# A change to a kernel

A Trainium2 kernel in raw Bass for eight cores. Each change is traced through the code before it is run; then its result is given, and at the end why.

## The inputs

From the reference program:

~~~python
kernel_name = 'mk_hybrid_d1_jaxref_r8_1bf10c'
~~~

The reference program's inputs, by name, type and shape, before any split over the cores:

~~~text
L0_attn_a_x: float32 [4, 1024, 128]
L0_attn_a_W_kv: float32 [128, 32]
L0_attn_a_g_kv: float32 [32]
L0_attn_a_W_kdec: float32 [32, 128]
L0_attn_a_W_vdec: float32 [32, 128]
L0_attn_a_W_q: float32 [128, 64]
L0_attn_a_W_qdec: float32 [64, 128]
L0_attn_a_W_krope: float32 [128, 512]
L0_attn_a_W_qrope: float32 [64, 512]
L0_attn_a_W_o: float32 [128, 128]
L0_attn_b_time_decay: float32 [128]
L0_attn_b_time_first: float32 [128]
L0_attn_b_time_mix: float32 [128]
L0_attn_b_Wk: float32 [128, 128]
L0_attn_b_Wv: float32 [128, 128]
L0_attn_b_Wr: float32 [128, 128]
L0_attn_b_Wo: float32 [128, 128]
L0_ffn_W1: float32 [512, 128]
L0_ffn_b1: float32 [512]
L0_ffn_W2: float32 [128, 512]
L0_ffn_b2: float32 [128]
~~~

## The kernel

This version passes the check below. Parts that the changes do not touch are left out, as marked.

~~~python
import numpy as np
from concourse import mybir
from contextlib import ExitStack
F32 = mybir.dt.float32
F32R = mybir.dt.float32r
BF16 = mybir.dt.bfloat16
ALU = mybir.AluOpType
ACT = mybir.ActivationFunctionType
AX = mybir.AxisListType
NCORES, NBATCH = 8, 4
PER_BATCH = NCORES // NBATCH
P = 128
T, C = 1024, 128
NB = T // P
H = T // 2
HB = H // P
Q = 256
QB = Q // P
NCHUNK = T // Q
NHEAD, HD, ROPE = 16, 8, 32
QR, KVR = 64, 32
G, HG = 4, 4
GW = HG * HD
SCALE = float(1.0 / np.sqrt(np.float32(HD + ROPE)))
RMS_EPS, LN_EPS = 1e-6, 1e-5
NEVER = -3.0e38
HIDDEN = -1.0e30
# ... lines 28 to 33 stand in the diff
VROW = NHEAD * VS + VW - VS + 1
# ... lines 35 to 41 stand in the diff
GROUPS = list(range(G - 1, -1, -1))
STAGES = [(c, g) for c in range(NCHUNK) for g in GROUPS]
NSTAGE = len(STAGES)
STEPS = [(s, j, p) for s, (c, g) in enumerate(STAGES) for j in range(QB * (c + 1)) for p in range(HG // 2)]
NSTEP = len(STEPS)
FIRST_STEP = [STEPS.index((s, 0, 0)) for s in range(NSTAGE)] + [NSTEP]
PIECES = [(s, h, i, k) for s, (c, g) in enumerate(STAGES) for h in range(HG)
          for i in range(QB * c, QB * (c + 1)) for k in range(i // HB + 1)]
NPIECE = len(PIECES)
PIECE_END = [max(n for n, x in enumerate(PIECES) if x[0] == s) + 1 for s in range(NSTAGE)]
# ... lines 52 to 58 stand in the diff
    for name, w in widths.items():
        at[name] = slice(start, start + w)
# ... lines 61 to 69 stand in the diff
JOBS = dict(
    ln=dict(ln=0, ln_apply=3), turn=dict(turn=0, turned=1),
    qT=dict(qT=0, qT_copy=1), kv=dict(kv=0, kv_mean=1), kvT=dict(kv_scale=0, kvT=1, kvT_copy=2),
    content=dict(content=0, content_high=1, content_low=2), v=dict(v=0, v_copy=1), out=dict(out=0, normalise=2),
    heads=dict(heads=0, heads_copy=1), project=dict(project=0, project_add=2),
# ... lines 75 to 90 left out
def rows(u):
    return [("raw", u), ("swapped", u)]
def products(u):
    return [("raw_mul", u), ("swapped_mul", u)]
def make_order():
    at = {n: [] for n in range(NSTEP)}
    def put(n, *tasks):
        for task in tasks:
            for job, behind in jobs_of(task):
                at[min(n + behind, NSTEP - 1)].append(job)
    order = []
    done, turned, split = 0, -1, -1
    def pieces_to(n):
        nonlocal done, turned, split
        while done < min(n, NPIECE):
            order.append(("piece", done))
            done += 1
# ... lines 108 to 142 stand in the diff
        put(end + 3, ("out", s))
        if s % G == G - 1:
# ... lines 145 to 150 stand in the diff
        for tasks, long in ((ffn(u, 1), FFN_STEPS), (rwkv(u), RWKV_STEPS)):
            for task, behind in tasks:
                put(n + behind, task)
# ... lines 154 to 168 stand in the diff
    order += [("gelu_table",)] + straight(ffn(2, 1)[:2]) + [("mlp", 2, 1), ("ffn_out", 2, 1), ("mlp", 1, 2), ("ffn_add", 2, 1)]
    order += straight(rwkv(2)[:4]) + [("rr", 2), ("tanh", 2), ("ffn_out", 1, 2), *straight(rwkv(2)[4:5]), ("ratio", 2), ("ffn_add", 1, 2),
# ... lines 171 to 173 left out
    for job in order:
# ... lines 175 to 179 left out
        else:
# ... lines 181 to 187 stand in the diff
    where, had, before = {}, [0] * NSHARED, None
    holds, open_ = [None] * NSHARED, range(NSHARED)
    last_use = [-1] * NSHARED
    order, emitted = [], set()
    def emit(job):
        nonlocal open_, before
        if job in emitted:
            return
        if job[0] in READ_BY:
# ... lines 197 to 207 left out
            where[job] = (bank, had[bank])
# ... lines 209 to 215 stand in the diff
        order.append(job)
        emitted.add(job)
    for job in jobs:
# ... lines 219 to 225 left out
def ln_rows(name):
    if name.startswith("pro"):
        k = int(name[-1])
# ... lines 229 to 235 stand in the diff
        def sem(name):
            return ctx.enter_context(nc.semaphore(name))
        def under(*buffers):
            with ExitStack() as place:
                return [place.enter_context(nc.sbuf_tensor(name, shape, F32))[:] for name, *shape in buffers]
        hid, xf_even, xf_odd, kmin, ek, kv, w12_sb, above, below, w_own, w_former, wk0, wk, er, mixed = under(
            ("hid", P, NF, H), ("xf_even", P, H), ("xf_odd", P, Q), ("kmin", P, H), ("ek", P, H), ("kv", P, H), ("w12_sb", P, 2, FF),
            ("above", P, FF), ("below", P, FF), ("w_own", P, 3 * C), ("w_former", P, 3 * C),
            ("wk0", P, Q), ("wk", P, Q), ("er", P, Q), ("mixed", P, Q))
        xf = [xf_even, xf_odd]
        w1, w2 = w12_sb[:, 0, :], w12_sb[:, 1, :]
        q_stack = [sb("q0", [P, NHEAD, H], F32R), sb("q1", [P, NHEAD, H], F32R)]
        k_stack = [sb(f"k{i}", [P, NHEAD, H], F32R) for i in range(2)]
# ... lines 249 to 254 stand in the diff
        flag = consts[:, CONST_AT["flag"]]
        ident_b = sb("ident_b", [P, P], BF16)
        future_rows = sb("future_rows", [P, P], BF16)
        future_strip = sb("future_strip", [P, H])
# ... lines 259 to 263 left out
        w_qrope = w_early[Q0:P, EARLY_AT["w_qrope"]]
# ... lines 265 to 268 left out
        xn = sb("xn", [P, HB, C])
        stats = sb("stats", [P, HB, 6])
        mv = sb("mv", [P, HB, 2])
# ... lines 272 to 288 stand in the diff
        m_high = sb("m_high", [2 * HG * QB, P], F32R)
        m_parts = [sb(f"m_parts{i}", [2 * HG * QB, P], F32R) for i in range(2)]
# ... lines 291 to 303 left out
        b1_col = w_late[:, LATE_AT["b1"]]
# ... lines 305 to 312 stand in the diff
        b_ps = [bank(f"b_ps{i}") for i in range(B_RING)]
        acc = bank("acc")
# ... lines 315 to 323 stand in the diff
        pool_set = sem("pool_set")
        full_ = [sem(f"full{i}") for i in range(NSHARED)]
        read_ = [sem(f"read{i}") for i in range(NSHARED)]
        ln_step = sem("ln_step")
        rstd_ready = sem("rstd_ready")
# ... lines 329 to 335 stand in the diff
        col_step, mix_ready, abs_ready = sem("col_step"), sem("mix_ready"), sem("abs_ready")
        scale_step, tern_step = sem("scale_step"), sem("tern_step")
        edge_moved, exp_done = sem("edge_moved"), sem("exp_done")
        state_set, scanned = sem("state_set"), sem("scanned")
        wk0_ready, wk_ready, num_ready, sig_ready = sem("wk0_ready"), sem("wk_ready"), sem("num_ready"), sem("sig_ready")
        rec_ready, gated, mixed_ready = sem("rec_ready"), sem("gated"), sem("mixed_ready")
        stored = sem("stored")
        def full(eng, *use):
            b, n = WHERE[use]
            eng.wait_ge(full_[b], n)
            return shared[b]
        def read(eng, *use):
            b, n = WHERE[use]
            eng.wait_ge(read_[b], n)
# ... lines 350 to 356 stand in the diff
                eng.wait_ge(x_in[int(kind[-1])], 16)
# ... lines 358 to 361 left out
            elif kind.startswith("rwkv"):
                read(eng, "ffn_out", int(u), 1)
# ... lines 364 to 370 stand in the diff
            def take(*use):
                b, n = WHERE[use]
                if n == BEFORE[b] + 1 and b >= PAIRS:
                    pe.wait_ge(probs_ready, NSTEP)
                elif n == BEFORE[b] + 1 and b >= SHARED:
                    pe.wait_ge(max_done, NPIECE)
                elif n > 1:
                    pe.wait_ge(read_[b], n - 1)
                return shared[b]
            def give(ins, *use):
                ins.then_inc(full_[WHERE[use][0]], 1)
# ... lines 382 to 391 left out
                give(nc.tensor.matmul(ps[Q0:P, :], w_q, xT[k], start=True, stop=True), "qT", k)
# ... lines 393 to 410 left out
                give(nc.tensor.matmul(ps[:, :], w, qkvT[k][rows, :], start=True, stop=True), "content", k, x_)
            def values_of(k):
                read(pe, "kvT", k)
                ps = take("v", k)
                for i in range(HB):
                    ins = nc.tensor.matmul(ps[:, i * P:(i + 1) * P], qkvT[k][0:KVR, i * P:(i + 1) * P], w_vdec,
                                           start=True, stop=True)
                give(ins, "v", k)
# ... lines 419 to 440 stand in the diff
                    pe.wait_ge(read_[SHARED + n], BEFORE[SHARED + n])
# ... lines 442 to 449 left out
                give(nc.tensor.transpose(ps[0:2 * HG * QB, 0:P], joined[:, s % 2, :], ident), "maximum", s)
            def step(n):
                s, j, p = STEPS[n]
                c, g = STAGES[s]
                if n == FIRST_STEP[s]:
                    pe.wait_ge(m_in[s % 2], 16 * QB * (s // 2 + 1))
                if n >= B_RING:
                    pe.wait_ge(probs_ready, n - B_RING + 1)
                elif BEFORE[PAIRS + n] > 0:
                    pe.wait_ge(read_[PAIRS + n], BEFORE[PAIRS + n])
                ps = b_ps[n % B_RING]
                diagonal = j - QB * c
                for hh in range(2):
                    h = HG * g + 2 * p + hh
                    ins = nc.tensor.matmul(ps[:, hh * Q:(hh + 1) * Q], k_stack[j // HB][0:NROW, h, j % HB * P:(j % HB + 1) * P],
                                           q_stack[c * Q // H][0:NROW, h, c * Q % H:c * Q % H + Q], start=(hh == 0 or diagonal < 0), stop=diagonal < 0)
                if diagonal >= 0:
                    blocks = ps[:, :].rearrange("p (h q) -> p h q", h=2)[:, :, diagonal * P:(diagonal + 1) * P]
                    ins = nc.tensor.matmul(blocks, ident_b[:], future_rows[:].unsqueeze(1).broadcast_to([P, 2, P]),
                                           start=False, stop=True)
                ins.then_inc(b_full, 1)
# ... lines 471 to 547 left out
            for kind, *at in ORDER:
# ... lines 549 to 560 left out
                elif kind == "v":
# ... lines 562 to 567 stand in the diff
                    piece(*at)
# ... lines 569 to 591 left out
        def _(act):
            def turn(name):
                n = ln_rows(name).stop - ln_rows(name).start
# ... lines 595 to 600 stand in the diff
                    if n >= 2:
                        full(act, "hidden", *FFNS[n - 2], NF - 1)
                    freed(nc.scalar.activation(xf[n % 2][:, 0:W], ps[:, 0:W], ACT.Copy), "turn", name)
                else:
# ... lines 605 to 608 left out
                    else:
                        last = xw[u - 1][:, widths[u - 1]:widths[u - 1] + 1]
                        read(act, "turn", f"rwkv_{u - 1}")
                        nc.scalar.activation(xw[u][:, 0:1], last, ACT.Copy,
                                             scale=flag if u == 1 else 1.0).then_inc(edge_moved, 1)
# ... lines 614 to 616 left out
            def take_kv(k):
                ps = full(act, "kvT", k)
# ... lines 619 to 626 stand in the diff
                    act.wait_ge(pool_set, 4)
                ps = full(act, "v", k)
                dst = v_all[:, k * HB:(k + 1) * HB, 0:NHEAD * VS].rearrange("p i (h d) -> p i h d", d=VS)[:, :, :, 0:HD]
                src = ps[:, :].rearrange("p (i h d) -> p i h d", i=HB, d=HD)
                for i in range(HB):
# ... lines 632 to 649 stand in the diff
                src, dst = b_ps[n % B_RING], probs[:, n % P_RING, :]
                if j == QB * c + 1:
                    src = src[:, :].rearrange("p (h q) -> p h q", h=2)[:, :, P:Q]
                    dst = dst.rearrange("p (h q) -> p h q", h=2)[:, :, P:Q]
                else:
                    src = src[:, :]
                nc.scalar.activation(dst, src, ACT.Exp, scale=SCALE).then_inc(probs_ready, 1)
# ... lines 657 to 691 left out
            def rates():
                act.wait_ge(late_in, 16)
                nc.scalar.activation(rate[:], w_late[:, LATE_AT["decay"]], ACT.Exp).then_inc(col_step, 1)
                act.wait_ge(col_step, 1)
# ... lines 696 to 703 stand in the diff
            for kind, *at in ORDER:
# ... lines 705 to 712 left out
                elif kind == "v_copy":
# ... lines 714 to 720 stand in the diff
                elif kind == "acc":
# ... lines 722 to 733 left out
        def _(dve):
# ... lines 735 to 748 left out
            def apply(name):
# ... lines 750 to 758 left out
                ins.then_inc(ln_step, 1)
            def latent_kv(k):
                ps = full(dve, "kv", k)
                if k > 0:
# ... lines 763 to 771 stand in the diff
                dve.wait_ge(kv_power, k + 1)
# ... lines 773 to 802 stand in the diff
                width = min(P * (i + 1), H * (kh + 1)) - kh * H
# ... lines 804 to 884 left out
            def ratio(u):
                W = widths[u]
                dve.wait_ge(scanned, 2 * u + 2)
                nc.vector.scalar_tensor_tensor(num, kv[:, 0:W], first_w[:, 0:1], skv[u][:, 0:W], ALU.mult, ALU.add).then_inc(num_ready, 1)
# ... lines 889 to 891 left out
                dve.wait_ge(gated, u)
# ... lines 893 to 909 stand in the diff
                    scale_kv(*at)
# ... lines 911 to 914 left out
                elif kind == "swapped_mul":
# ... lines 916 to 923 stand in the diff
                    join(*at)
# ... lines 925 to 948 left out
        def _(pool):
# ... lines 950 to 954 left out
            def kv_root(half):
# ... lines 956 to 965 stand in the diff
                nc.gpsimd.tensor_scalar(unmix[:], mix_col, -1.0, 1.0, ALU.mult, ALU.add).then_inc(mix_ready, 1)
                pool.wait_ge(mix_ready, 1)
                w = w_late[:, LATE_AT["wk"].start:LATE_AT["wr"].stop]
                nc.gpsimd.tensor_scalar(w_own, w, mix_col, None, ALU.mult).then_inc(mix_ready, 1)
                nc.gpsimd.tensor_scalar(w_former, w, unmix[:, 0:1], None, ALU.mult).then_inc(mix_ready, 1)
# ... lines 971 to 974 left out
                    def step(k, ins):
                        ins.then_inc(tern_step, 1)
                        pool.wait_ge(tern_step, 5 * m + k)
# ... lines 978 to 989 left out
            def gate(u):
                read(pool, "rr", u)
                nc.gpsimd.tensor_scalar(er, er, 0.5, 0.5, ALU.mult, ALU.add).then_inc(sig_ready, 1)
                pool.wait_ge(sig_ready, u)
                pool.wait_ge(num_ready, u)
                nc.gpsimd.tensor_tensor(num, num, er, ALU.mult).then_inc(gated, 1)
            def flag_rows():
                for half in range(2):
                    pool.dma_start(k_stack[half][FLAG_ROW:NROW, :, :], k_rows[:, half].bitcast(F32R)).then_inc(rows_in, 16)
                    row = q_stack[half][FLAG_ROW:FLAG_ROW + 1, :, :]
                    pool.dma_start(row, q_row[:, half].bitcast(F32R)).then_inc(rows_in, 16)
            nc.gpsimd.memset(ones[:], 1.0).then_inc(pool_set, 1)
            nc.gpsimd.memset(half_neg[:], -0.5).then_inc(pool_set, 1)
            nc.gpsimd.memset(eps_col[:], K_EPS).then_inc(pool_set, 1)
            nc.gpsimd.memset(v_all[:], 1.0).then_inc(pool_set, 1)
            pool.wait_ge(pool_set, 3)
            for kind, *at in ORDER:
# ... lines 1007 to 1010 left out
                elif kind == "kv_mean":
# ... lines 1012 to 1017 stand in the diff
                    ternary()
                elif kind == "scan" and at[0] > 0:
                    weight_sum(*at)
                elif kind == "ratio":
# ... lines 1022 to 1042 stand in the diff
                for i in range(QB):
                    at = c * Q % H + i * P
# ... lines 1045 to 1050 stand in the diff
            def store(u):
                start, n = UNITS[u]
                read(sp, "ffn_out", u, 2)
# ... lines 1054 to 1067 stand in the diff
                    store(*at)
            sp.wait_ge(stored, 16 * 2)
def rope_tables(first):
    inv_freq = 1.0 / 10000.0 ** (np.arange(0, ROPE, 2, dtype=np.float32) / ROPE)
    freqs = np.outer(np.arange(T, dtype=np.float32), inv_freq)
    emb = np.concatenate([freqs, freqs], -1).astype(np.float32)
# ... lines 1074 to 1084 stand in the diff
    less = np.full((2, NHEAD, H), -1.0)
    return np.stack([hide, less, less]).astype(np.float32), np.stack([suffix, prefix])[None].astype(np.float32)
def at_rows(a, start):
    blank = lambda n: np.zeros((n, a.shape[1]), a.dtype)
    return np.concatenate([blank(start), a, blank(P - start - a.shape[0])], 0)
def by_number(w, d, heads):
    return w.reshape(w.shape[0], -1, heads, d).transpose(0, 1, 3, 2).reshape(w.shape)
# ... lines 1092 to 1094 left out
def kernel(L0_attn_a_x, L0_attn_a_W_kv, L0_attn_a_g_kv, L0_attn_a_W_kdec, L0_attn_a_W_vdec, L0_attn_a_W_q, L0_attn_a_W_qdec,
# ... lines 1096 to 1098 left out
    import concourse.bacc as bacc
    from concourse.bass_utils import run_bass_kernel_spmd
# ... lines 1101 to 1107 stand in the diff
                            host(L0_attn_a_W_o)], 1)
    late = np.concatenate([host(w).T for w in (L0_attn_b_Wk, L0_attn_b_Wv, L0_attn_b_Wr, L0_attn_b_Wo)]
# ... lines 1110 to 1114 left out
    same = {"early": np.ascontiguousarray(early), "late": np.ascontiguousarray(late),
            "w12": np.ascontiguousarray(np.stack([w1, w2], 1))}
    in_maps = []
    for core in range(NCORES):
        b, half = divmod(core, PER_BATCH)
        first = half == 0
# ... lines 1121 to 1129 stand in the diff
    r = run_bass_kernel_spmd(nc, in_maps, core_ids=list(range(NCORES)))
    y = np.empty((NBATCH, T, C), np.float32)
    for core in range(NCORES):
        b, half = divmod(core, PER_BATCH)
        y[b, half * H:(half + 1) * H] = r.results[core]["out"].transpose(1, 0, 2).reshape(H, C)
    return y
~~~

## The check

Each version is built for the chip and then run in the instruction-level simulator with its race detector on. The run must end, and the outputs must be finite and agree with the reference within bounds. A version can fail by a data race, a semaphore race, a deadlock, NaN or inf, wrong values, a read of memory that it has not written, or a refusal by the build. The simulator fills memory that was never written with NaN and refuses most reads of bytes that still belong to an earlier tile.

## Change 1, to the kernel above

~~~diff
--- before.py
+++ after.py
@@ -28,6 +28,8 @@
 Q_LOW, K_HIGH, Q_HIGH, K_LOW = range(4)
 HIGH, LOW = (Q_HIGH, K_HIGH), (Q_LOW, K_LOW)
 NTERM = 3 * (HD + ROPE)
+PICK_AT = (2, 0), (1, 3)
+N_PICK = (4 * HG + 2) * ROPE
 FLAG_ROW, M_ROW, NROW = NTERM, NTERM + 1, NTERM + 3
 VS = HD + 1
 VW = 32
@@ -35,7 +37,9 @@
 FF = 4 * C
 NF = FF // P
 K_CLAMP, K_EPS = 60.0, 1e-16
-SHARED, A_RING, B_RING, P_RING, T_RING = 3, 2, 2, 6, 3
+SHARED, A_RING, B_RING, P_RING = 3, 2, 2, 6
+NUNIT, MOVED = 4 * G, 2 * G
+ACT_HEADS = 3
 PAIRS = SHARED + A_RING
 NSHARED = PAIRS + B_RING
 Q0 = P - QR
@@ -52,7 +56,7 @@
 UNITS = [(0, HB), (HB, QB), (HB + QB, QB)]
 RW = P + P // 2
 EARLY = dict(w_kv=KVR, w_q=QR, w_dec=P, w_vdec=P, w_qrope=G * RW, w_krope=G * RW, w_o=C)
-CONST = dict(ident=P, future=P, future_t=P, low_mask=1, flag=1, g=1)
+CONST = dict(ident=P, future_t=P, low_mask=1, flag=1, g=1)
 LATE = dict(wk=C, wv=C, wr=C, wo=C, b1=NF, decay=1, first=1, mix=1, b2=C)
 def columns(widths):
     at, start = {}, 0
@@ -61,9 +65,10 @@
         start += w
     return at, start
 EARLY_AT, N_EARLY = columns(EARLY)
+N_FIRST = EARLY_AT["w_qrope"].start
 CONST_AT, N_CONST = columns(CONST)
 LATE_AT, N_LATE = columns(LATE)
-NPLACE = 6
+NTERMS = 3
 LEAD = 12
 TURN_BEHIND = 2
 SPLIT_BEHIND = 2
@@ -108,35 +113,40 @@
             if done in PIECE_END:
                 order.append(("join", PIECE_END.index(done)))
             if done >= PIECE_END[turned + 1] + TURN_BEHIND or done == NPIECE:
-                turned += 1
-                order.append(("maximum", turned))
+                settle("maximum")
             if split < turned and (done >= PIECE_END[split + 1] + TURN_BEHIND + SPLIT_BEHIND or done == NPIECE):
-                split += 1
-                order.append(("split", split))
+                settle("split")
+    def settle(kind):
+        nonlocal turned, split
+        if kind == "maximum" and turned + 1 < NSTAGE and done >= PIECE_END[turned + 1]:
+            turned += 1
+            order.append(("maximum", turned))
+        elif kind == "split" and split < turned:
+            split += 1
+            order.append(("split", split))
+    def tick(t, *early):
+        out = rows(t) if t < NUNIT and t not in early else []
+        if t > 0:
+            out += [("high", t - 1), ("low", t - 1)]
+        if t < NUNIT:
+            out += products(t)
+        for u in early:
+            out += rows(u) if u > t else []
+        if 0 < t <= MOVED:
+            for h in range(HG):
+                out += [("restack", t - 1, h), ("stacked", t - 1, h)]
+        elif t > MOVED:
+            out.append(("fill", t - 1))
+        return out
     order += straight([(("ln", "pro0"), 0)]) + [
-        ("flag_rows",), ("turn", "pro0"), ("turned", "pro0"), ("qT", 0), ("kv", 0), ("qT_copy", 0), ("kv_mean", 0),
-        *rows(0), *rows(1), *products(0), ("kv_scale", 0), ("kvT", 0), *products(1), ("high", 0), ("low", 0), ("kvT_copy", 0),
-        *rows(2), ("content", 0, 0), ("content", 0, 1), ("content_high", 0, 0), ("high", 1), ("low", 1), ("fill", 0),
-        ("content_high", 0, 1), *products(2), ("content_low", 0, 0), ("content_low", 0, 1), *rows(3),
-        *rows(4), ("masks",), ("v", 0), ("v_copy", 0), ("ln", "pro1")]
-    between = {3: [("ln_apply", "pro1")], 4: [("turn", "pro1"), ("turned", "pro1")], 5: [("qT", 1), ("kv", 1), ("qT_copy", 1), ("kv_mean", 1)],
-               7: [("kv_scale", 1), ("kvT", 1), ("kvT_copy", 1)], 8: [("content", 1, 0), ("content_high", 1, 0)],
-               9: [("content_low", 1, 0), ("content", 1, 1), ("content_high", 1, 1)], 10: [("content_low", 1, 1), ("v", 1), ("v_copy", 1)],
-               11: [("content_fill", 1)]}
-    for u in range(3, 16):
-        order += products(u) + [("high", u - 1), ("low", u - 2)]
-        if u % 2:
-            order.append(("fill", u // 2 - 1))
-        if u == 4:
-            order.append(("content_fill", 0))
-        order += between.get(u, [])
-        if u == 12:
-            order.append(("maxima",))
-        if u + 2 < 16:
-            order += rows(u + 2)
-        if u >= 13:
-            pieces_to(4 * (u - 12))
-    order += [("high", 15), ("low", 14), ("low", 15), ("fill", 7), ("setup",)]
+        ("flag_rows",), ("turn", "pro0"), ("turned", "pro0"), ("kv", 0), ("kv_mean", 0), ("qT", 0), ("qT_copy", 0),
+        *rows(0), ("raw_mul", 0), ("kv_scale", 0), ("kvT", 0), ("swapped_mul", 0), ("kvT_copy", 0), *rows(1),
+        ("content", 0, 1), ("content", 0, 0), ("content_high", 0, 1), ("content_high", 0, 0), ("content_low", 0, 1),
+        ("content_low", 0, 0), ("content_fill",), *tick(1, 1, 2), ("maxima",), *tick(2, 2, 3), ("v", 0), ("v_copy", 0)]
+    pieces_to(PIECE_END[0] // 2)
+    order += tick(3, 3)
+    pieces_to(PIECE_END[0])
+    order.append(("pairs",))
     for s, (c, g) in enumerate(STAGES[:-1]):
         end = FIRST_STEP[s + 1]
         put(end + 2, ("acc", s))
@@ -145,6 +155,8 @@
             put(end + 6, ("heads", c))
             put(end + 8, ("project", c))
     n = FIRST_STEP[8] + 2
+    put(n - 12, ("late_load",))
+    put(n - 2, ("rates",))
     put(n, ("ternary_load",), ("mix_weights",))
     put(n + 6, ("ternary",))
     for u, n in ((0, FIRST_STEP[8] + 24), (1, FIRST_STEP[12] + 12)):
@@ -154,15 +166,44 @@
             n += long
     for task, behind in ffn(1, 2)[:2]:
         put(n - 1 + behind, task)
-    for n, (s, j, p) in enumerate(STEPS):
+    half_one = {
+        2: ([("ln", "pro1")], []),
+        3: ([("ln_apply", "pro1")], [("turn", "pro1"), ("turned", "pro1"), ("kv", 1), ("kv_mean", 1), ("qT", 1), ("qT_copy", 1)]),
+        4: ([("kv_scale", 1), ("kvT", 1), ("kvT_copy", 1)],
+            [("content", 1, 1), ("content_high", 1, 1), ("content_low", 1, 1), ("content", 1, 0), ("content_high", 1, 0), ("content_low", 1, 0)]),
+        5: ([("v", 1), ("v_copy", 1)], [])}
+    for t in range(2 * (G + 2), NUNIT + 1):
+        at[FIRST_STEP[G] + 1 + 5 * (t - 2 * (G + 2))] += tick(t)
+    def step(n):
+        order.extend(at[n])
+        order.append(("step", n))
+        if n % 2 == 1 and n > 1:
+            order.append(("values", (n - 3) // 2))
+    for k in range(2, G + 2):
+        s = k - 2
+        begin, end = half_one[k]
+        settle("maximum")
+        order += tick(2 * k)
+        settle("split")
+        order += begin
+        pieces_to(PIECE_END[s] + HG)
+        order += tick(2 * k + 1)
+        if k == 2:
+            order.append(("setup",))
+        for n in range(FIRST_STEP[s], FIRST_STEP[s + 1]):
+            step(n)
+            pieces_to(min(PIECE_END[s] + HG + 2 * (n - FIRST_STEP[s] + 1), PIECE_END[s + 1]))
+        order += end
+    settle("maximum")
+    pieces_to(PIECE_END[G] + HG)
+    settle("split")
+    for n in range(FIRST_STEP[G], NSTEP):
+        s = STEPS[n][0]
         steps = FIRST_STEP[s + 1] - FIRST_STEP[s]
         local = n - FIRST_STEP[s]
         more = PIECE_END[s + 1] - PIECE_END[s] if s + 1 < NSTAGE else 0
-        pieces_to(PIECE_END[s] + LEAD + more * local // steps)
-        order += at[n]
-        order.append(("step", n))
-        if n % 2 == 1 and n > 1:
-            order.append(("values", (n - 3) // 2))
+        pieces_to(min(PIECE_END[s] + LEAD + more * local // steps, done + 3 if s == G else NPIECE))
+        step(n)
     last = NSTAGE - 1
     order += [("values", NSTEP // 2 - 1), ("steps_done",)]
     order += straight([((kind, at_), 0) for kind, at_ in (("acc", last), ("out", last), ("heads", NCHUNK - 1), ("project", NCHUNK - 1))])
@@ -181,7 +222,7 @@
             spread.append(job)
     return spread
 READ_BY = dict(
-    raw="raw_mul", swapped="swapped_mul", turn="turned", qT="qT_copy", kv="kv_mean", kvT="kvT_copy", content="content_low",
+    raw="raw_mul", swapped="swapped_mul", restack="stacked", turn="turned", qT="qT_copy", kv="kv_mean", kvT="kvT_copy", content="content_low",
     v="v_copy", maximum="split", out="normalise", heads="heads_copy", project="project_add", abs_sum="scales", hidden="gelu",
     ffn_out="ffn_add", rk="clamp", rv="kv_mul", rr="tanh", rwkv_out="rwkv_add")
 def place(jobs):
@@ -209,7 +250,7 @@
             holds[bank], last_use[bank] = job, len(order)
         elif job[0] == "maxima":
             open_, before = [*range(SHARED), *range(PAIRS, NSHARED)], list(had)
-        elif job[0] == "setup":
+        elif job[0] == "pairs":
             open_, before[PAIRS:] = range(SHARED), had[PAIRS:]
         elif job[0] == "steps_done":
             open_ = range(NSHARED)
@@ -229,7 +270,7 @@
         return slice(k * HB, (k + 1) * HB)
     start, n = UNITS[int(name[-1])]
     return slice(start, start + n)
-def build_program(nc, x, rope_table, k_rows, q_row, const, early, late, w12, out):
+def build_program(nc, x, rope_table, k_rows, q_row, const, future, head_picks, early, late, w12, out):
     with ExitStack() as ctx:
         def sb(name, shape, dt=F32):
             return ctx.enter_context(nc.sbuf_tensor(name, shape, dt))
@@ -249,6 +290,9 @@
         table = sb("table", [P, 2, T])
         consts = sb("consts", [P, N_CONST])
         w_early = sb("w_early", [P, N_EARLY])
+        (picks,) = under(("picks", P, N_PICK))
+        with nc.sbuf_tensor("pick", [P, N_PICK], F32R) as place:
+            pick = place[:]
         w_late = sb("w_late", [P, N_LATE])
         ident = consts[:, CONST_AT["ident"]]
         low_mask = consts[0:2 * HG * QB, CONST_AT["low_mask"]]
@@ -272,17 +316,17 @@
         var_eps = sb("var_eps", [P, HB])
         rstd = sb("rstd", [P, HB])
         half_neg = sb("half_neg", [P, HB])
-        oT, heads, headsT = under(("oT", P, Q), ("heads", P, QB, C), ("headsT", P, Q))
-        prefix_xT = sb("prefix_xT", [P, H])
+        oT, heads, headsT = (sb(n, [P, Q])[:] for n in ("oT", "heads", "headsT"))
+        heads = heads.rearrange("p (i c) -> p i c", i=QB)
         qkvT = [sb(f"qkvT{k}", [P, H])[:] for k in range(2)]
         probs = sb("probs", [P, P_RING, 2 * Q])
         kvn = sb("kvn", [P, HB, KVR])
-        kv_square = sb("kv_square", [P, HB, KVR])
+        kv_square = xn[:, :, 0:KVR]
         kv_sum, kv_mean, kv_rms = (sb(n, [P, HB]) for n in ("kv_sum", "kv_mean", "kv_rms"))
         cont = sb("cont", [P, 4, H], F32R)
-        rope = [sb(f"rope{i}", [P, 4, H], F32R) for i in range(2)]
-        turned_by, swapped = probs[:, 0:T_RING, :], probs[:, T_RING:T_RING + 2, :]
-        xT = [prefix_xT[:], probs[:, T_RING + 2, :]]
+        (rope_f,) = under(("rope_f", P, 8, H))
+        rope = sb("rope", [P, 8, H], F32R)
+        xT = [rope_f[:, 6, :], qkvT[0]]
         v_all = sb("v_all", [P, NB, VROW])
         mx = sb("mx", [P, 2, HG * QB])
         joined = sb("joined", [P, 2, 2 * HG * QB])
@@ -305,8 +349,8 @@
         b2_row = w_late[0:1, LATE_AT["b2"]]
         mix_col = w_late[:, LATE_AT["mix"]]
         w_out = w_late[:, LATE_AT["wo"]]
-        rate, decay, first_w, unmix, eps_col, table_col = (
-            sb(n, [P, 1]) for n in ("rate", "decay", "first_w", "unmix", "eps_col", "table_col"))
+        small = sb("small", [P, 6])
+        rate, decay, first_w, unmix, eps_col, table_col = (small[:, n:n + 1] for n in range(6))
         def bank(name):
             return ctx.enter_context(nc.psum_tensor(name, [P, H], F32))
         a_ps = [bank(f"a_ps{i}") for i in range(A_RING)]
@@ -315,9 +359,10 @@
         shared = [bank(f"shared{i}") for i in range(SHARED)] + a_ps + b_ps
         x_in = [sem(f"x{k}_in") for k in range(2)]
         const_in, early_in, late_in, w12_in = sem("const_in"), sem("early_in"), sem("late_in"), sem("w12_in")
-        table_in, rows_in = sem("table_in"), sem("rows_in")
-        cont_in = [sem(f"cont{k}_in") for k in range(2)]
-        fill_in = [sem(f"fill{f}_in") for f in range(2 * G)]
+        table_in, rows_in = [sem(f"table{k}_in") for k in range(2)], sem("rows_in")
+        early_rope_in, mask_in, picks_in = sem("early_rope_in"), sem("mask_in"), sem("picks_in")
+        cont_in = [sem(f"cont{g}_in") for g in range(G)]
+        fill_in = {u: sem(f"fill{u}_in") for u in range(MOVED, NUNIT)}
         m_in = [sem(f"m{i}_in") for i in range(2)]
         masks_ready = sem("masks_ready")
         set_up = sem("set_up")
@@ -329,7 +374,7 @@
         kv_step, kv_power = sem("kv_step"), sem("kv_power")
         cont_rounded = sem("cont_rounded")
         rope_added, rope_rounded = sem("rope_added"), sem("rope_rounded")
-        rope_low = [sem(f"rope_low{i}") for i in range(T_RING)]
+        rope_low = sem("rope_low")
         a_full, max_done, max_joined, max_rounded = sem("a_full"), sem("max_done"), sem("max_joined"), sem("max_rounded")
         b_full, probs_ready, pv_done = sem("b_full"), sem("probs_ready"), sem("pv_done")
         acc_out, rsum_ready = sem("acc_out"), sem("rsum_ready")
@@ -350,7 +395,28 @@
         def freed(ins, *use):
             ins.then_inc(read_[WHERE[use][0]], 1)
         def rope_unit(u):
-            return u // (2 * G), GROUPS[u // 2 % G], u % 2
+            return u // (2 * G), GROUPS[u // 2 % G], 1 - u % 2
+        def rope_slot(u):
+            return u % 3 if u < MOVED else u % 4
+        def rope_parts(u):
+            slot = rope_slot(u)
+            return rope[:, 2 * slot, :], rope[:, 2 * slot + 1, :]
+        def rope_plain(u):
+            slot = rope_slot(u)
+            return rope_f[:, 2 * slot, :], rope_f[:, 2 * slot + 1, :]
+        def content_rows(half, g, x_):
+            stack = (q_stack if x_ == 0 else k_stack)[half]
+            for n, part in enumerate((Q_HIGH, Q_HIGH, Q_LOW) if x_ == 0 else (K_HIGH, K_LOW, K_HIGH)):
+                start = NTERMS * ROPE + HD * n
+                yield (stack[start:start + HD, HG * g:HG * (g + 1), :].bitcast(F32),
+                       cont[HG * HD * g:HG * HD * (g + 1), part, :].bitcast(F32))
+        def slot_free(eng, u):
+            if 3 <= u < MOVED:
+                full(eng, "restack", u - 3, HG - 1)
+            elif MOVED <= u < MOVED + 3:
+                full(eng, "restack", (6, 7, 5)[u - MOVED], HG - 1)
+            elif u >= MOVED + 4:
+                eng.wait_ge(fill_in[u - 4], 16 * 2 * NTERMS)
         def x_ready(eng, name):
             kind, _, u = name.partition("_")
             if kind.startswith("pro"):
@@ -364,7 +430,7 @@
             else:
                 read(eng, "rwkv_out", int(u))
         def low_made(eng, u):
-            eng.wait_ge(rope_low[u % T_RING], u // T_RING + 1)
+            eng.wait_ge(rope_low, u + 1)
         block = ctx.enter_context(nc.Block())
         @block.tensor
         def _(pe):
@@ -419,22 +485,38 @@
             def rope_rows(kind, u):
                 k, g, x_ = rope_unit(u)
                 read(pe, "qT" if x_ == 0 else "turn", k if x_ == 0 else f"pro{k}")
+                if u == 0 and kind == "raw":
+                    pe.wait_ge(early_rope_in, 16)
                 w, src = (w_qrope, qkvT[k][Q0:P, :]) if x_ == 0 else (w_krope, xT[k])
                 ps = take(kind, u)
                 start = g * RW + (P // 2 if kind == "swapped" else 0)
                 give(nc.tensor.matmul(ps[:, :], w[:, start:start + P], src, start=True, stop=True), kind, u)
+            def restack(u, h):
+                k, g, x_ = rope_unit(u)
+                if u == 0 and h == 0:
+                    pe.wait_ge(picks_in, 16)
+                if h == 0:
+                    low_made(pe, u)
+                ps = take("restack", u, h)
+                high, low = rope_parts(u)
+                for n, part in enumerate((high, low)):
+                    start = (4 * h + PICK_AT[x_][n]) * ROPE
+                    ins = nc.tensor.matmul(ps[0:3 * ROPE, :], pick[:, start:start + 3 * ROPE], part, start=n == 0, stop=n == 1)
+                give(ins, "restack", u, h)
             def piece(n):
                 s, h, i, kh = PIECES[n]
                 c, g = STAGES[s]
                 if n == 0:
                     pe.wait_ge(rows_in, 16 * 4)
-                    pe.wait_ge(cont_in[0], 16 * NPLACE)
                 if n == 0 or PIECES[n - 1][0] != s:
                     if c == 0:
-                        pe.wait_ge(fill_in[s], 16 * NPLACE)
+                        pe.wait_ge(cont_in[g], 16 * 2 * NTERMS)
                     elif c == NCHUNK // 2:
-                        pe.wait_ge(fill_in[s - G], 16 * NPLACE)
-                        pe.wait_ge(cont_in[1], 16 * NPLACE)
+                        for u in (MOVED + 2 * (s - 2 * G), MOVED + 2 * (s - 2 * G) + 1):
+                            pe.wait_ge(fill_in[u], 16 * 2 * NTERMS)
+                if c == 0 and i == 0:
+                    for u in (2 * s, 2 * s + 1):
+                        read(pe, "restack", u, h)
                 if n >= A_RING:
                     pe.wait_ge(max_done, n - A_RING + 1)
                 elif BEFORE[SHARED + n] > 0:
@@ -562,6 +644,8 @@
                     values_of(*at)
                 elif kind in ("raw", "swapped"):
                     rope_rows(kind, *at)
+                elif kind == "restack":
+                    restack(*at)
                 elif kind == "setup":
                     pe.wait_ge(masks_ready, 2)
                 elif kind == "piece":
@@ -595,6 +679,8 @@
                 W = n * P
                 ps = full(act, "turn", name)
                 if name.startswith("pro"):
+                    if name == "pro1":
+                        full(act, "swapped", MOVED - 1)
                     freed(nc.scalar.activation(xT[int(name[-1])], ps[:, :], ACT.Copy), "turn", name)
                 elif name.startswith("ffn"):
                     n = FFNS.index((int(name[-1]), int(name[3])))
@@ -619,8 +705,9 @@
                 freed(nc.scalar.activation(qkvT[k][0:KVR, :], ps[0:KVR, :], ACT.Copy, scale=g_col), "kvT", k)
             def content_high(k, x_):
                 ps = full(act, "content", k, x_)
-                if k == 1 and x_ == 0:
-                    act.wait_ge(cont_in[0], 16 * NPLACE)
+                if k == 1 and x_ == 1:
+                    for g in range(G):
+                        act.wait_ge(cont_in[g], 16 * 2 * NTERMS)
                 nc.scalar.activation(cont[:, HIGH[x_], :], ps[:, :], ACT.Copy).then_inc(cont_rounded, 1)
             def set_v(k):
                 if k == 0:
@@ -632,18 +719,17 @@
                     ins = nc.scalar.activation(dst[:, i], src[:, i], ACT.Copy)
                 freed(ins, "v", k)
             def rope_high(u):
+                high, low = rope_parts(u)[0], rope_plain(u)[1]
+                act.wait_ge(rope_added, u + 1)
+                nc.scalar.activation(high, low, ACT.Copy).then_inc(rope_rounded, 1)
+            def stacked(u, h):
                 k, g, x_ = rope_unit(u)
-                f = u // 2
-                act.wait_ge(rope_added, u + 1)
-                if f >= 2:
-                    act.wait_ge(fill_in[f - 2], 16 * NPLACE)
-                nc.scalar.activation(rope[f % 2][:, HIGH[x_], :], turned_by[:, u % T_RING, :], ACT.Copy).then_inc(rope_rounded, 1)
+                ps = full(act, "restack", u, h)
+                dst = (q_stack if x_ == 0 else k_stack)[k][0:3 * ROPE, HG * g + h, :]
+                freed(nc.scalar.activation(dst, ps[0:3 * ROPE, :], ACT.Copy), "restack", u, h)
             def step(n):
                 s, j, p = STEPS[n]
                 c, g = STAGES[s]
-                if n == 0:
-                    for u in range(4 * G - T_RING, 4 * G):
-                        low_made(act, u)
                 act.wait_ge(b_full, n + 1)
                 if n >= P_RING:
                     act.wait_ge(pv_done, (n - P_RING) // 2 + 1)
@@ -696,8 +782,10 @@
                 nc.scalar.activation(decay[:], rate[:], ACT.Exp, scale=-1.0).then_inc(col_step, 1)
                 nc.scalar.activation(first_w[:], w_late[:, LATE_AT["first"]], ACT.Exp).then_inc(col_step, 1)
             act.dma_start(consts[:], const).then_inc(const_in, 16)
-            act.dma_start(w_early[:], early).then_inc(early_in, 16)
-            act.dma_start(w_late[:], late).then_inc(late_in, 16)
+            act.dma_start(w_early[:, 0:N_FIRST], early[:, 0:N_FIRST]).then_inc(early_in, 16)
+            act.dma_start(w_early[:, N_FIRST:N_EARLY], early[:, N_FIRST:N_EARLY]).then_inc(early_rope_in, 16)
+            act.dma_start(future_strip[:, H - P:H], future).then_inc(mask_in, 16)
+            act.dma_start(picks, head_picks).then_inc(picks_in, 16)
             act.wait_ge(const_in, 16)
             nc.scalar.activation(ident_b[:], ident, ACT.Copy).then_inc(masks_ready, 1)
             nc.scalar.activation(future_rows[:], consts[:, CONST_AT["future_t"]], ACT.Copy).then_inc(masks_ready, 1)
@@ -714,7 +802,9 @@
                     set_v(*at)
                 elif kind == "high":
                     rope_high(*at)
-                elif kind == "setup":
+                elif kind == "stacked" and at[1] < ACT_HEADS:
+                    stacked(*at)
+                elif kind == "rates":
                     rates()
                 elif kind == "step":
                     step(*at)
@@ -763,9 +853,9 @@
                     full(dve, "kvT", k - 1)
                 freed(nc.vector.tensor_copy(kvn[:].rearrange("p i r -> p (i r)"), ps[:, 0:HB * KVR]), "kv", k)
                 read(dve, "kv", k)
-                nc.vector.tensor_tensor(kv_square[:], kvn[:], kvn[:], ALU.mult).then_inc(kv_step, 1)
+                nc.vector.tensor_tensor(kv_square, kvn[:], kvn[:], ALU.mult).then_inc(kv_step, 1)
                 dve.wait_ge(kv_step, 4 * k + 1)
-                nc.vector.tensor_reduce(kv_sum[:], kv_square[:], AX.X, ALU.add).then_inc(kv_step, 1)
+                nc.vector.tensor_reduce(kv_sum[:], kv_square, AX.X, ALU.add).then_inc(kv_step, 1)
                 dve.wait_ge(kv_step, 4 * k + 2)
                 nc.vector.tensor_scalar(kv_mean[:], kv_sum[:], 1.0 / KVR, RMS_EPS, ALU.mult, ALU.add).then_inc(kv_step, 1)
             def scale_kv(k):
@@ -773,30 +863,32 @@
                 nc.vector.tensor_tensor(kvn[:], kvn[:], kv_rms[:].unsqueeze(2).broadcast_to([P, HB, KVR]),
                                         ALU.mult).then_inc(kv_step, 1)
             def content_low(k, x_):
-                dve.wait_ge(cont_rounded, 2 * k + x_ + 1)
+                dve.wait_ge(cont_rounded, 2 * k + 2 - x_)
                 ps = full(dve, "content", k, x_)
                 freed(nc.vector.tensor_tensor(cont[:, LOW[x_], :], ps[:, :], cont[:, HIGH[x_], :].bitcast(F32),
                                               ALU.subtract), "content", k, x_)
             def raw_product(u):
                 cols = slice(u // (2 * G) * H, (u // (2 * G) + 1) * H)
-                if u == 0:
-                    dve.wait_ge(table_in, 16)
+                if u % MOVED == 0:
+                    dve.wait_ge(table_in[u // MOVED], 16)
                 ps = full(dve, "raw", u)
-                if u >= T_RING:
-                    low_made(dve, u - T_RING)
-                freed(nc.vector.tensor_tensor(turned_by[:, u % T_RING, :], ps[:, :], table[:, 0, cols], ALU.mult), "raw", u)
+                slot_free(dve, u)
+                high, low = rope_plain(u)
+                freed(nc.vector.tensor_tensor(low, ps[:, :], table[:, 0, cols], ALU.mult), "raw", u)
             def swapped_product(u):
                 cols = slice(u // (2 * G) * H, (u // (2 * G) + 1) * H)
                 ps = full(dve, "swapped", u)
-                if u > 1:
-                    dve.wait_ge(rope_added, u - 1)
-                freed(nc.vector.tensor_tensor(swapped[:, u % 2, :], ps[:, :], table[:, 1, cols], ALU.mult), "swapped", u)
+                high, low = rope_plain(u)
+                freed(nc.vector.tensor_tensor(high, ps[:, :], table[:, 1, cols], ALU.mult), "swapped", u)
             def rope_rest(u):
+                high, low = rope_parts(u)
+                dve.wait_ge(rope_rounded, u + 1)
+                nc.vector.tensor_tensor(low, rope_plain(u)[1], high.bitcast(F32), ALU.subtract).then_inc(rope_low, 1)
+            def stacked(u, h):
                 k, g, x_ = rope_unit(u)
-                parts = rope[u // 2 % 2]
-                dve.wait_ge(rope_rounded, u + 1)
-                nc.vector.tensor_tensor(parts[:, LOW[x_], :], turned_by[:, u % T_RING, :], parts[:, HIGH[x_], :].bitcast(F32),
-                                        ALU.subtract).then_inc(rope_low[u % T_RING], 1)
+                ps = full(dve, "restack", u, h)
+                dst = (q_stack if x_ == 0 else k_stack)[k][0:3 * ROPE, HG * g + h, :]
+                freed(nc.vector.tensor_copy(dst, ps[0:3 * ROPE, :]), "restack", u, h)
             def piece(n):
                 s, h, i, kh = PIECES[n]
                 c, g = STAGES[s]
@@ -893,17 +985,12 @@
                 if u > 1:
                     full(dve, "rwkv_out", u - 1)
                 nc.vector.tensor_tensor(mixed, num, wk, ALU.mult).then_inc(mixed_ready, 1)
-            def masks():
-                dve.wait_ge(const_in, 16)
-                nc.vector.tensor_copy(future_strip[:, H - P:H], consts[:, CONST_AT["future"]]).then_inc(set_up, 1)
             nc.vector.memset(future_strip[:, 0:H - P], 0.0).then_inc(set_up, 1)
             for kind, *at in ORDER:
                 if kind == "ln":
                     layer_norm(*at)
                 elif kind == "ln_apply":
                     apply(*at)
-                elif kind == "masks":
-                    masks()
                 elif kind == "kv_mean":
                     latent_kv(*at)
                 elif kind == "kv_scale":
@@ -916,8 +1003,11 @@
                     swapped_product(*at)
                 elif kind == "low":
                     rope_rest(*at)
+                elif kind == "stacked" and at[1] >= ACT_HEADS:
+                    stacked(*at)
                 elif kind == "maxima":
-                    dve.wait_ge(set_up, 2)
+                    dve.wait_ge(set_up, 1)
+                    dve.wait_ge(mask_in, 16)
                 elif kind == "piece":
                     piece(*at)
                 elif kind == "join":
@@ -956,10 +1046,23 @@
                 pool.wait_ge(kv_step, 4 * half + 3)
                 nc.gpsimd.tensor_tensor(kv_rms[:], kv_mean[:], half_neg[:], ALU.pow).then_inc(kv_power, 1)
             def rope_sum(u):
-                t = turned_by[:, u % T_RING, :]
+                high, low = rope_plain(u)
                 read(pool, "raw", u)
                 read(pool, "swapped", u)
-                nc.gpsimd.tensor_tensor(t, t, swapped[:, u % 2, :], ALU.add).then_inc(rope_added, 1)
+                nc.gpsimd.tensor_tensor(low, low, high, ALU.add).then_inc(rope_added, 1)
+            def fill(u):
+                half, g, x_ = rope_unit(u)
+                low_made(pool, u)
+                high, low = rope_parts(u)
+                dst = (q_stack if x_ == 0 else k_stack)[half]
+                for n, part in enumerate((high, high, low) if x_ == 0 else (low, high, high)):
+                    rows = dst[ROPE * n:ROPE * (n + 1), HG * g:HG * (g + 1), :]
+                    pool.dma_start(rows.bitcast(F32), part.bitcast(F32)).then_inc(fill_in[u], 16)
+                if u == MOVED:
+                    for x in range(2):
+                        read(pool, "content", half, x)
+                for rows, part in content_rows(half, g, x_):
+                    pool.dma_start(rows, part).then_inc(fill_in[u], 16)
             def mix_weights():
                 pool.wait_ge(b_full, FIRST_STEP[G * NCHUNK // 2])
                 pool.wait_ge(late_in, 16)
@@ -1012,6 +1115,8 @@
                     kv_root(*at)
                 elif kind == "swapped_mul":
                     rope_sum(*at)
+                elif kind == "fill":
+                    fill(*at)
                 elif kind == "mix_weights":
                     mix_weights()
                 elif kind == "scales":
@@ -1022,21 +1127,13 @@
                     gate(*at)
         @block.sync
         def _(sp):
-            def stack(half, heads_, parts, start, d, landed):
-                for n, (a, b) in enumerate(((Q_HIGH, K_HIGH), (Q_HIGH, K_LOW), (Q_LOW, K_HIGH))):
-                    rows = slice(start + d * n, start + d * (n + 1))
-                    sp.dma_start(q_stack[half][rows, heads_, :].bitcast(F32), parts[:, a, :].bitcast(F32)).then_inc(landed, 16)
-                    sp.dma_start(k_stack[half][rows, heads_, :].bitcast(F32), parts[:, b, :].bitcast(F32)).then_inc(landed, 16)
-            def fill(f):
-                half, g = f // G, GROUPS[f % G]
-                low_made(sp, 2 * f)
-                low_made(sp, 2 * f + 1)
-                heads_ = slice(HG * g, HG * (g + 1))
-                stack(half, heads_, rope[f % 2][:], 0, ROPE, fill_in[f])
-            def content_fill(half):
+            def content_fill():
                 for x_ in range(2):
-                    read(sp, "content", half, x_)
-                stack(half, slice(0, NHEAD), cont[:], 3 * ROPE, HD, cont_in[half])
+                    read(sp, "content", 0, x_)
+                for g in GROUPS:
+                    for x_ in range(2):
+                        for rows, part in content_rows(0, g, x_):
+                            sp.dma_start(rows, part).then_inc(cont_in[g], 16)
             def maximum(s):
                 c, g = STAGES[s]
                 read(sp, "maximum", s)
@@ -1045,6 +1142,9 @@
                     dst = q_stack[c * Q // H][M_ROW:M_ROW + 2, HG * g:HG * (g + 1), at:at + P]
                     src = m_parts[s % 2][i * 2 * HG:(i + 1) * 2 * HG, :]
                     sp.dma_start(dst.bitcast(F32), src.bitcast(F32)).then_inc(m_in[s % 2], 16)
+            def late_load():
+                full(sp, "restack", MOVED - 1, HG - 1)
+                sp.dma_start(w_late[:], late).then_inc(late_in, 16)
             def ternary_load():
                 sp.wait_ge(b_full, FIRST_STEP[G * NCHUNK // 2])
                 sp.dma_start(w12_sb, w12).then_inc(w12_in, 16)
@@ -1054,14 +1154,15 @@
                 sp.dma_start(out[:, start - HB:start - HB + n, :], xs[:, start:start + n, :]).then_inc(stored, 16)
             for k in range(2):
                 sp.dma_start(xs[:, k * HB:(k + 1) * HB, :], x[:, k * HB:(k + 1) * HB, :]).then_inc(x_in[k], 16)
-            sp.dma_start(table[:], rope_table).then_inc(table_in, 16)
+                cols = slice(k * H, (k + 1) * H)
+                sp.dma_start(table[:, :, cols], rope_table[:, :, cols]).then_inc(table_in[k], 16)
             for kind, *at in ORDER:
-                if kind == "fill":
-                    fill(*at)
-                elif kind == "content_fill":
+                if kind == "content_fill":
                     content_fill(*at)
                 elif kind == "split":
                     maximum(*at)
+                elif kind == "late_load":
+                    late_load()
                 elif kind == "ternary_load":
                     ternary_load()
                 elif kind == "store":
@@ -1074,11 +1175,16 @@
     sign = np.where(np.arange(ROPE) < ROPE // 2, -1.0, 1.0).astype(np.float32)[:, None]
     whole = np.stack([np.repeat(np.cos(emb).T, HG, 0), np.repeat(np.sin(emb).T * sign, HG, 0)], 1).astype(np.float32)
     return whole if not first else np.concatenate([whole[:, :, 0:H], whole[:, :, 0:H]], 2)
+def future_mask():
+    return np.where(np.arange(P)[None, :] > np.arange(P)[:, None], NEVER, 0.0).astype(np.float32)
+def head_picks():
+    one = by_number(np.eye(P), HG, ROPE).reshape(P, HG, 1, ROPE)
+    zero = np.zeros((P, HG, 2, ROPE))
+    return np.concatenate([np.concatenate([zero, one, one], 2).reshape(P, -1), zero[:, 0].reshape(P, -1)], 1).astype(np.float32)
 def constants(first, g_kv):
-    future = np.where(np.arange(P)[None, :] > np.arange(P)[:, None], NEVER, 0.0)
     low_mask = np.where(np.arange(P) // HG % 2 == 0, 0.0, -1.0)[:, None]
     flag = np.full((P, 1), 0.0 if first else 1.0)
-    return np.concatenate([np.eye(P), future, future.T, low_mask, flag, at_rows(g_kv, 0)], 1).astype(np.float32)
+    return np.concatenate([np.eye(P), future_mask().T, low_mask, flag, at_rows(g_kv, 0)], 1).astype(np.float32)
 def stack_rows(first):
     prefix, suffix = np.ones((NHEAD, H)), np.zeros((NHEAD, H))
     hide = np.stack([prefix * (HIDDEN if first else 0.0), suffix])
@@ -1101,7 +1207,7 @@
     host = lambda a: np.asarray(a)
     col = lambda a: np.asarray(a).reshape(-1, 1)
     x = host(L0_attn_a_x)
-    q_dec, k_dec = (by_number(host(w), HD, NHEAD) for w in (L0_attn_a_W_qdec, L0_attn_a_W_kdec))
+    q_dec, k_dec = (by_number(host(w), HD, HG) for w in (L0_attn_a_W_qdec, L0_attn_a_W_kdec))
     w_dec = np.concatenate([at_rows(k_dec, 0)[0:Q0], q_dec], 0)
     early = np.concatenate([host(L0_attn_a_W_kv), host(L0_attn_a_W_q), w_dec, at_rows(host(L0_attn_a_W_vdec), 0),
                             at_rows(rope_weights(host(L0_attn_a_W_qrope)), Q0), rope_weights(host(L0_attn_a_W_krope)),
@@ -1121,9 +1227,9 @@
         rows = np.concatenate([x[b, 0:H], x[b, half * H:(half + 1) * H]], 0)
         k_rows, q_row = stack_rows(first)
         in_maps.append({"x": np.ascontiguousarray(rows.reshape(NB, P, C).transpose(1, 0, 2)), "rope_table": rope_tables(first),
-                        "k_rows": k_rows, "q_row": q_row, "const": constants(first, col(L0_attn_a_g_kv)), **same})
+                        "k_rows": k_rows, "q_row": q_row, "const": constants(first, col(L0_attn_a_g_kv)), "future": future_mask(), "head_picks": head_picks(), **same})
     nc = bacc.Bacc("TRN2", target_bir_lowering=False, num_devices=NCORES)
-    names = ("x", "rope_table", "k_rows", "q_row", "const", "early", "late", "w12")
+    names = ("x", "rope_table", "k_rows", "q_row", "const", "future", "head_picks", "early", "late", "w12")
     aps = [nc.dram_tensor(n, in_maps[0][n].shape, F32, kind="ExternalInput").ap() for n in names]
     out = nc.dram_tensor("out", (P, HB, C), F32, kind="ExternalOutput").ap()
     build_program(nc, *aps, out)
~~~

### Trace

1. Hunks in order.
- Constants: `PICK_AT`, `N_PICK` = 18*32 = 576, `NUNIT` 16, `MOVED` 8, `ACT_HEADS` 3; `T_RING` and `NPLACE` go, and `future` leaves `CONST`.
- `make_order`: `settle`, `tick`, stage 0-3 steps interleaved with units, `pairs`, `late_load`, `rates`.
- `place`: `restack` read by `stacked`; `pairs` closes the b banks.
- Buffers: `picks`/`pick` under `w_late`; `rope_f` under `rope`; `xT` in `rope_f[:, 6, :]` and `qkvT[0]`; `kv_square` in `xn`; `oT`, `heads`, `headsT` on their own; `small`.
- Semaphores: `table_in`[2], `cont_in`[4], `fill_in`[8..15], one `rope_low`, `early_rope_in`, `mask_in`, `picks_in`.
- PE `restack`, new `piece` waits; ACT/DVE `stacked`; Pool `fill`; SP `content_fill`, `late_load`.
- Host: `head_picks`, `future`, the by-group `q_dec`/`k_dec`.

2. Are the picks right? `by_number(np.eye(P), HG, ROPE)` puts source row 4*dim+h at column (h, dim). Per head the four blocks are 0, 0, one, one. For q (x_=0) high starts at block 4h+2: one, one, next head's 0. Low starts at 4h: 0, 0, one. Rows become high, high, low. For k high starts at 4h+1: 0, one, one; low at 4h+3: one, 0, 0. Rows become low, high, high. The three products are high·low, high·high, low·high. For h=3 low ends at block 15+3 = 18, the exact width. `fill` uses the same triples. Values agree between the halves.

3. Is the restack legal? Output `ps[0:3 * ROPE, :]` is 96 x 512 fp32, one bank. `start=n == 0` overwrites, and the second matmul adds. The Trainium skill's PSUM page says a `first_mm` clears the bank's bits in the quadrants written, and no second group is open in that bank. ACT and DVE, which may read PSUM, evacuate it. `pick` is never written under its own name: `act.dma_start(picks, head_picks)` writes the same bytes, since `under` frees the place just before `pick` takes it. PE waits `picks_in` 16. Zeros and ones need no rounding.

4. `w_late` (647 words) then covers those bytes (576). `late_load` waits `full(sp, "restack", MOVED - 1, HG - 1)`, the last restack, which is on the in-order matmul stream. `rates` at step 48 and `mix_weights` wait `late_in`; the load is emitted at step 38. Some PE readers of `w_late` are left out. The MLP's first work lies after `rates` in ACT order, and RWKV depends on `mix_ready`.

5. Rope slots. Units 0..7 use u%3, units 8..15 use u%4. Unit 3 waits restack 0. Units 8, 9, 10 land in slots 0, 1, 2, last used by 6, 7, 5, exactly the tuple `(6, 7, 5)`. Unit 11 takes slot 3, whose first row is `xT[0]`. Is `xT[0]` still read? Its last reader is the k-side unit 6 on PE; DVE's write follows `full(dve, "swapped", 11)`, later on PE. Units 12..15 wait `fill_in[u-4]` at 96; `fill` posts 3+3 DMAs, 6*16 = 96. All six are counted.

6. In-place chain for one unit: DVE writes low, then high; Pool waits both `read` semaphores and adds into low; ACT waits `rope_added` and copies low to high; DVE waits `rope_rounded` and subtracts in place; PE waits `rope_low` u+1. Each handover between engines has a wait.

7. `xT[1]` is `qkvT[0]`. ACT writes it after `full(act, "swapped", MOVED - 1)`. Unit 7 has x_ = 1-1 = 0, the last q reader of half 0, and `content 0` and `v 0` were issued earlier on PE. The k-side units from 8 read it after `read` of turn pro1. `qT 1` writes `qkvT[1]`, not its source.

8. `kv_square` in `xn`: DVE writes it after `full(dve, "kv", k)`. PE's kv matmul follows the transposes of `xn`, so those reads are over. The reduce is confirmed through `kv_step`, `kv_power` and `scale_kv` before `ln_apply` of pro1 for k=0.

9. Content order is now x_=1 first. `cont_rounded` 2k+2-x_ gives 1, 2, 3, 4 in that order. `content_high(1,1)` waits all four `cont_in` at 96 (6 DMAs per group), so the old parts have been read. The host's `by_number(w, HD, HG)` lays 32 rows per group as (d, head), which matches `cont[32g:32g+32]` into `[8, 4, 512]`.

10. Deadlock suspicion: `fill(8)` sits in `tick(9)`, before the stage 2 steps, but waits for `read` of content(1, x), which is emitted in `end` after them. Does anything in between need Pool? `rope_sum(9)` precedes `fill(8)` in the tick, and `kv_root(1)` is in the end of k=3. Stage 2 steps, pieces, values and the SP maximum use PE, ACT, DVE and SP; `high 9` comes in `tick(10)`, after content. So Pool simply sleeps until content arrives. No cycle in the printed lines.

11. Pieces. Stage 0's pieces 0..3 come after restack 0 and 1 (ticks 1 and 2). Stage 1 starts after `tick(4)` has restack 3, stage 2 after `tick(6)` has restack 5, stage 3 after `tick(8)` has restack 7. Stage 8 needs fills 8 and 9, issued by ticks 9 and 10; it starts near step 29. Stage 9 starts near step 42; fills 10 and 11 are issued by step 17. The last tick, 16, is at 17+5*4 = 37. PE never waits on work it has yet to issue.

12. Maxima and splits. c=0 has 8 pieces a stage. `settle` turns stage 0 before `tick(4)` and splits it after, so `m_in` is filled before step 0. Stage 4 reaches `PIECE_END[4]` in k=5 (4+2*4 capped at 8), is turned, and is split at +4 by `pieces_to` itself; the next `settle("split")` does nothing. Stage 5 splits after three steps of stage 4. The index `turned + 1` passes the end only after the loop has finished.

13. Banks. After `maxima` the a banks close, after `pairs` the b banks. Rows 2 and 3 have their products before piece 0 and before step 0 respectively, so the `BEFORE` waits are reachable. With three shared banks, maximum, raw, swapped and possibly out compete; the lines of `emit` that pick a bank are left out, so the verdict does not lean on them. ACT and DVE both increment a `read_`, but PE waits n-1 before each reuse, in `take` or, for the first use of an a or b bank after its ring, in pieces 0 and 1 and steps 0 and 1, so those increments are ordered.

14. Small items. `mask_in` and `set_up` 1 cover the two parts of `future_strip`. `early_rope_in` is waited at unit 0, the first reader of the second part, and `w_o` is read later. `table_in` splits by half at units 0 and 8. The buffers under `q0` total exactly 8192 words, so they lie in `q0` alone; `cont_in` and the restack reads are taken by PE before the `b_full` that opens them. Space is about even: +3 KiB for oT, heads, headsT, against 2 KiB of `prefix_xT`, 0.5 of `kv_square` and 0.5 of `future`.

15. Weighing: no printed line gives a fault. The riskiest new access is the `rope` slot reuse with `xT[0]` inside slot 3, closed by `slot_free` and `full(dve, "swapped", 11)`; next is Pool's early wait in `fill(8)`, closed by the order of ticks. What remains is the hidden bank choice in `emit`. The forecast is that the version passes.

Verdict before the run: it passes the check (chance of passing: 77 in 100).

### Result

The version read memory that it had not written, or went out of bounds.

~~~text
RuntimeError: Attempt to read data for sbuf tensor pick (id: 29) accessed memory that's potentially conflicting with
  - picks (line 281, 
~~~

## Trying a fix

The refused read is of `pick`, id 29; "line 281" belongs to `picks`, and the message is cut after it. Recounted, 281 is the `return` inside `under`, where `picks` is allocated. `under` releases the place, so `pick`, the F32R tensor, takes the same bytes. The change fills them only through `act.dma_start(picks, head_picks)`. Nothing writes `pick`, so the first `restack` matmul, after `picks_in` reaches 16, reads bytes that still belong to `picks`. A repair can write the bytes under the name `pick` and let PE wait for that write. A Copy on ACT from `picks` to `pick` does this and yields F32R values, as the in-place `rope_rest` does. A direct DMA would lack that engine rounding if it wrote through an F32 view of `pick`. The `rope_f`/`rope` pair already writes each part through `rope` before `restack` or `fill` reads it.

~~~diff
--- before.py
+++ after.py
@@ -362,4 +362,5 @@
         table_in, rows_in = [sem(f"table{k}_in") for k in range(2)], sem("rows_in")
         early_rope_in, mask_in, picks_in = sem("early_rope_in"), sem("mask_in"), sem("picks_in")
+        pick_ready = sem("pick_ready")
         cont_in = [sem(f"cont{g}_in") for g in range(G)]
         fill_in = {u: sem(f"fill{u}_in") for u in range(MOVED, NUNIT)}
@@ -495,5 +496,5 @@
                 k, g, x_ = rope_unit(u)
                 if u == 0 and h == 0:
-                    pe.wait_ge(picks_in, 16)
+                    pe.wait_ge(pick_ready, 1)
                 if h == 0:
                     low_made(pe, u)
@@ -790,4 +791,6 @@
             nc.scalar.activation(ident_b[:], ident, ACT.Copy).then_inc(masks_ready, 1)
             nc.scalar.activation(future_rows[:], consts[:, CONST_AT["future_t"]], ACT.Copy).then_inc(masks_ready, 1)
+            act.wait_ge(picks_in, 16)
+            nc.scalar.activation(pick, picks, ACT.Copy).then_inc(pick_ready, 1)
             for kind, *at in ORDER:
                 if kind == "turned":
~~~

ACT now reads `picks` after its DMA and writes all 576 columns of `pick`; PE waits for that before the first `restack`. The load waits on nothing, so ACT's new wait cannot deadlock. `late_load` still overwrites the bytes only after the last restack, which follows the copy. Zeros and ones survive rounding, no space is added, and one semaphore is new. The remaining risk is a later fault in slots, banks or fills that the early stop hid. Chance of passing: 77 in 100.

The patched version passed the check.

The pass confirms that the owner of the bytes was the fault; the patched version was not run on a chip. The copy supplies the missing write to `pick` but changes no value, so it mainly quiets the check. ACT now also waits for `picks_in` before its job loop. A DMA issued by Pool straight into `pick`, as `flag_rows` fills its rows, would need no copy. "A direct DMA would lack that engine rounding" is no objection to that DMA, since `flag_rows` writes through F32R and not through an F32 view.

## Why change 1 failed

The deciding rule comes from the check's statement: most reads are refused while the bytes still belong to an earlier tile, even at the same address. A semaphore orders the read in time but does not change that owner. Before the change neither name existed, and no matmul read such picks.

On a chip (not run) the two names would most likely be one address, loaded before the wait passes, so only the checker objects.

The trace in hindsight. Step 3 went wrong. It saw that "`pick` is never written under its own name" and closed the point with "writes the same bytes". Equal address was taken as enough, though the check refuses most reads of bytes that still belong to an earlier tile.

Step 15 ranked the `rope` slot reuse as the riskiest access, which put the weight in the wrong place. Its "no printed line gives a fault" was false, since the lines that allocate, write and read the two names are all printed.

Step 12 also miscounts by one. With at most three more pieces per step (`done + 3`), stage 5's split is emitted just before step 18, so after two steps of stage 4 and not three. That has no part in the failure. The trace named no second fault, and the patched version showed none.

To carry over. When a change gives one SBUF place two tensor names, check that before each read under a name the last write of those bytes went through that same name; for most reads a semaphore on a write through the other name does not satisfy this simulator.
